# A change to a kernel

A Trainium2 kernel in Tile for eight cores. Each change is traced through the code before it is run; then its result is given, and at the end why.

## The inputs

From the reference program:

~~~python
kernel_name = 'mk_adj_resnorm_d2_adj_r2_ae2b60'
_drawn_inputs = setup_float32
def setup_float32(seed: int=0):
    np.random.seed(seed)
    _w = jnp.asarray
    def _rec_inputs():
        import jax
        import jax.numpy as jnp
        _gk = jax.random.key(0)
        x = -0.000929 + 1 * jax.random.normal(jax.random.fold_in(_gk, 1), (4096, 128), jnp.float32)
        _a = jax.random.bernoulli(jax.random.fold_in(_gk, 2), 0.00390625, (4096, 4096))
        _a = jnp.logical_or(_a, jnp.eye(4096, dtype=bool))
        _af = _a.astype(jnp.float32)
        _af = _af * jax.random.uniform(jax.random.fold_in(_gk, 3), (4096, 4096), jnp.float32, 0.05, 1)
        adj = _af
        return (x, adj)
    x, adj = _rec_inputs()
    def _L0_gnn_setup():
        import jax, jax.numpy as jnp
        import numpy as np
        N = 4096
        H = 128
        key = jax.random.key(0)
        k_x, k_A, k_W = jax.random.split(key, 3)
        x = jax.random.normal(k_x, (N, H), dtype=jnp.float32)
        A = jax.random.uniform(k_A, (N, N), dtype=jnp.float32)
        alpha = jnp.array([0.5], dtype=jnp.float32)
        bound = 1.0 / np.sqrt(H)
        W = jax.random.uniform(k_W, (H, H), dtype=jnp.float32, minval=-bound, maxval=bound)
        b = jnp.zeros((H,), dtype=jnp.float32)
        t = jnp.zeros((1,), dtype=jnp.float32)
        return {'t': t, 'x': x, 'A': A, 'alpha': alpha, 'W': W, 'b': b}
    _L0_gnn_all = _L0_gnn_setup()
    _L0_gnn_in = {k: v for k, v in _L0_gnn_all.items() if k in ('t', 'alpha', 'W', 'b')}
    del _L0_gnn_all
    def _L1_gnn_setup():
        import jax, jax.numpy as jnp
        import numpy as np
        K = 5
        TAU = 0.5
        N = 4096
        IN_DIM = 128
        OUT_DIM = 128
        def _cheb_coeff(k_order: int, tau: float) -> jnp.ndarray:
            ks = jnp.arange(k_order, dtype=jnp.float32)
            x_k = jnp.cos(jnp.pi * (ks + 0.5) / k_order)
            return 2.0 / k_order * jnp.exp(-tau * x_k)
        key = jax.random.key(0)
        k1, k2, k3 = jax.random.split(key, 3)
        x = jax.random.normal(k1, (N, IN_DIM), dtype=jnp.float32)
        laplacian = jax.random.normal(k2, (N, N), dtype=jnp.float32) / np.sqrt(N)
        limit = np.sqrt(6.0 / (IN_DIM + OUT_DIM))
        theta = jax.random.uniform(k3, (K, IN_DIM, OUT_DIM), dtype=jnp.float32, minval=-limit, maxval=limit)
        return {'x': x, 'laplacian': laplacian, 'theta': theta}
    _L1_gnn_all = _L1_gnn_setup()
    _L1_gnn_in = {k: v for k, v in _L1_gnn_all.items() if k in ('theta',)}
    del _L1_gnn_all
    return {'x': x, 'adj': adj, 'L0_gnn_t': _L0_gnn_in['t'], 'L0_gnn_alpha': _L0_gnn_in['alpha'], 'L0_gnn_W': _L0_gnn_in['W'], 'L0_gnn_b': _L0_gnn_in['b'], 'L1_gnn_theta': _L1_gnn_in['theta']}
def setup_float32(seed=0):
    import zlib
    import numpy as np
    out = dict(_drawn_inputs(seed))
    spreads = {'L0_gnn_b': (0.0, 0.1)}
    factors = {}
    for name, (base, spread) in spreads.items():
        noise = np.random.default_rng([zlib.crc32(name.encode()), seed]).standard_normal(out[name].shape)
        drawn = base * np.exp(spread * noise) if base else spread * noise
        out[name] = jnp.asarray(drawn.astype(out[name].dtype))
    for name, factor in factors.items():
        out[name] = (out[name] * factor).astype(out[name].dtype)
    return out
def setup_inputs():
    return {k: jnp.asarray(v).astype(jnp.bfloat16) for k, v in setup_float32(0).items()}
~~~

## The kernel

This version passes the check below.

~~~python
import math
from concourse import bass
from concourse import mybir
NC = 8
P = 128
D = 128
N = 4096
RPC = N // NC
IB = RPC // P
NCH = N // P
K = 5
TAU = 0.5
EPS = 1e-5
BF = mybir.dt.bfloat16
F32 = mybir.dt.float32
ALU = mybir.AluOpType
ACT = mybir.ActivationFunctionType
ENG = mybir.EngineType
def input_shard_spec():
    rows = (("core_a", "core_b", "hbm"), None)
    return {"adj": rows}
NB = 4
CB = NCH // NB
LOADS = "A00 A01 X0 X1 A02 X2 A03 X3 a W t4 b A10 A11 A12 A13 A20 A21 A22 A23 A30 A31 A32 A33 th".split()
COST = {"W": 182, "a": 56, "A": 794, "X": 794, "b": 182, "t4": 182, "th": 728}
FILL = (0, 8, 20, 20)
def split(i):
    return [(0, 2), (2, 4)] if i < 3 else [(0, 2), (2, 3), (3, 4)]
def plan(loads=LOADS, first=10008, own_at=15300):
    arrive, t, idx = {}, first, {}
    for n, l in enumerate(loads):
        c = COST.get(l) or COST[l[0]]
        t += c
        if t > own_at and "own" not in arrive:
            t += 728
            arrive["own"] = t + 1000
        arrive[l] = t + 910
        idx[l] = n
    steps = {}
    def add(name, eng, dur, deps, prio, alloc=False, frees=None, at=0):
        engs = dur if isinstance(dur, dict) else {eng: dur}
        steps[name] = dict(engs=engs, deps=deps, prio=prio, alloc=alloc, frees=frees, at=at)
    PE_V, V_PE, VV = 190, 170, 130
    add(("small",), "v", 140, [], -50, at=arrive["a"])
    add(("xd",), "p", 2800, [], -30)
    add(("xT",), "t", 264, [], 3, alloc=True, at=arrive["own"])
    add(("xTc",), "s", 620, [(("xT",), PE_V), (("small",), VV)], 3, frees=("xT",))
    add(("W",), "t", 66, [], idx["W"], alloc=True, at=arrive["W"])
    add(("Wc",), "s", 158, [(("W",), PE_V)], -60, frees=("W",))
    add(("thp",), "t", 66, [], 6, alloc=True, at=arrive["t4"])
    add(("th4",), "v", 190, [(("thp",), PE_V)], -10, frees=("thp",))
    add(("xm",), "s", 1400, [(("xd",), 0)], 4, at=arrive["own"])
    add(("xs",), "p", 100, [(("xm",), 150)], -10)
    for i in range(IB):
        add(("xn", i), "p", 574, [(("xs",), 100)], -10)
    for k in range(K - 1):
        add(("th", k), "v", 100, [], 50 - k, at=arrive["th"])
    for i in range(IB):
        for t_ in range(IB):
            n = idx[f"A{i}{t_}"]
            at = arrive[f"A{i}{t_}"]
            add(("V", i, t_), "v", 602, [], n, at=at)
        seq = [(h, b) for h in range(len(split(i))) for b in range(NB)]
        for j, (h, b) in enumerate(seq):
            t0, t1 = split(i)[h]
            deps = [(("V", i, t_), V_PE) for t_ in range(t0, t1)]
            if i == 3:
                deps.append((("ab", 0), V_PE))
            if j:
                deps.append((("m", i, *seq[j - 1]), 0))
            add(("m", i, h, b), "t", (264 if t1 - t0 == 2 else 205) + (66 * FILL[b] if i == 0 and h == 0 else 0), deps, 20 * i + t0 + (1 if t1 - t0 == 2 else 0), at=arrive[f"X{b}"] - 66 * (FILL[b] if i == 0 and h == 0 else 0))
        last = ("m", i, *seq[-1])
        c = -100 + i
        add(("deg", i), "t", 800, [(last, 0)], c, alloc=True)
        add(("ab", i), "s", 251, [(last, PE_V), (("small",), VV)], c)
        add(("dg", i), "v", 90, [(("deg", i), PE_V), (("small",), VV)], c, frees=("deg", i))
        add(("i1", i), "v", 70, [(("dg", i), VV)], c + 5)
        add(("i2", i), "v", 75, [(("i1", i), VV)], c + 5)
        add(("i3", i), "v", 70, [(("i2", i), VV)], c + 5)
        add(("w", i), "t", 132, [(("xTc",), V_PE), (("ab", i), V_PE), (("Wc",), V_PE)], c, alloc=True)
        add(("u", i), "v", 263, [(("w", i), PE_V), (("i3", i), VV)], c, frees=("w", i))
        add(("z", i), "v", 202, [(("u", i), VV), (("xn", i), VV)], c)
        add(("zt", i), "t", 66, [(("z", i), V_PE)], c, alloc=True)
        add(("zc", i), "s", 158, [(("zt", i), PE_V)], c, frees=("zt", i))
        add(("e4", i), "t", 66, [(("zc", i), V_PE), (("th4",), V_PE)], c, alloc=True)
        add(("bs", i), "v", 202, [(("z", i), VV)], c)
        add(("ba", i), "v", 75, [(("bs", i), VV)], c)
        add(("sq", i), "s", 188, [(("ba", i), VV)], c)
        add(("rc", i), "v", 75, [(("sq", i), VV)], c)
        add(("ec", i), "s", 260, [(("e4", i), PE_V), (("rc", i), VV)], c, frees=("e4", i))
        add(("ap", i), "p", 763, [(("rc", i), VV)], c + 20)
        add(("x1", i), "t", 66, [(("ap", i), V_PE)], c, alloc=True)
        add(("xc", i), "s", 158, [(("x1", i), PE_V)], c + 20, frees=("x1", i))
        add(("send", 0, i), "p", 150, [(("ec", i), 100)], c)
    pre = [(0, 0), (1, 0), (0, 1), (1, 1), (0, 2), (1, 2), (2, 0), (2, 1)]
    post = [(0, 3), (1, 3), (2, 2), (2, 3), (3, 0), (3, 1), (3, 2), (3, 3)]
    for s in range(4):
        if s == 3:
            pre, post = pre[:6], post[:2] + pre[6:] + post[2:]
        for i in range(IB):
            dep = [(("fin", s - 2, i), V_PE)] if s > 1 else [(("xc", k), V_PE) for k in range(IB)] if s else []
            if s == 0 and i:
                dep = [(("ab", i), V_PE)]
            add(("base", s, i), "t", 66, dep + [(("xc", i), V_PE)] + [(("th", 3 - s), V_PE)], 1000 + 100 * s + 10 + i / 10)
            for g in range(IB):
                o = (pre + post).index((i, g))
                if s == 0:
                    o = g * 3 + i if i < 3 else 12 + g
                o += 10 if o >= 8 else 0
                d = [(("send", s, g), 2250)] + ([(("V", i, t_), V_PE) for t_ in range(IB)] if s == 0 else [])
                for hf in range(2):
                    add(("unit", s, i, g, hf), "t", 264, dep + d, 1000 + 100 * s + o)
            parts = [(("unit", s, i, g, hf), PE_V) for g in range(IB) for hf in range(2)] + [(("base", s, i), PE_V)]
            c = -200 + i
            if s < 3:
                add(("fin", s, i), "v", 263, parts, c)
                add(("send", s + 1, i), "p", 150, [(("fin", s, i), 100)], c)
            else:
                if i < 2:
                    add(("pf", i), "p", 900, [(("fin", 1, i), VV), (("ap", i), VV)], 100 + i, at=0)
                    add(("fin", 3, i), "v", 202, parts + [(("pf", i), VV)], c)
                    add(("fbs", i), "v", 202, [(("fin", 3, i), VV)], c)
                else:
                    add(("res", i), "t", 132, dep + [(("fin", 1, i), V_PE), (("xc", i), V_PE)], 1310)
                    add(("fbs", i), "v", 220, parts + [(("res", i), PE_V)], c)
                add(("fba", i), "v", 75, [(("fbs", i), VV)], c)
                add(("fsq", i), "s", 188, [(("fba", i), VV)], c)
                add(("frc", i), "v", 75, [(("fsq", i), VV)], c)
                add(("fap", i), "v", 256, [(("frc", i), VV)], c)
                add(("fsend", i), "p", 150, [(("fap", i), 100)], c)
    free = {"t": 11900, "v": 9500, "s": 12000, "p": 9500}
    ended, order = {}, []
    banks = {f"tp{k}": 0 for k in range(4)} | {"acc3": 0}
    holds = {}
    todo = dict(steps)
    rank = {n: j for j, n in enumerate(steps)}
    while todo:
        best = None
        for name, st in todo.items():
            if any(d not in ended for d, _ in st["deps"]):
                continue
            ready = max([st["at"]] + [ended[d] + l for d, l in st["deps"]])
            bank = None
            if st["alloc"]:
                avail = [(t, k) for k, t in banks.items() if t is not None]
                if not avail:
                    continue
                t, bank = min(avail)
                ready = max(ready, t)
            elif "acc3" in banks and name[:3] in (("unit", 0, 0), ("base", 0, 0)):
                if banks["acc3"] is None:
                    continue
                ready = max(ready, banks["acc3"])
            for e, dur in st["engs"].items():
                begin = max(ready, free[e])
                if e == "t":
                    dur = dur * 1.62 if begin < 13400 else dur
                key = (begin, st["prio"], begin + dur, rank[name])
                if best is None or key < best[0]:
                    best = (key, name, e, begin, dur, bank)
        _, name, e, begin, dur, bank = best
        ended[name] = free[e] = begin + dur
        st = todo.pop(name)
        if bank:
            banks[bank], holds[name] = None, bank
        elif name[:3] in (("unit", 0, 0), ("base", 0, 0)):
            banks.pop("acc3", None)
        if st["frees"]:
            banks[holds[st["frees"]]] = begin + dur + 150
        order.append((begin, name, e, bank))
    order.sort(key=lambda o: o[0])
    return order, ended
def _coeffs():
    return [2.0 / K * math.exp(-TAU * math.cos(math.pi * (k + 0.5) / K)) for k in range(K)]
def kernel(tc, ins, outs):
    nc = tc.nc
    x, adj = ins["x"], ins["adj"]
    W, bvec, alpha, theta = ins["L0_gnn_W"], ins["L0_gnn_b"], ins["L0_gnn_alpha"], ins["L1_gnn_theta"]
    out = outs[0]
    ck = _coeffs()
    LCH = 16
    with (
        tc.sbuf_pool(name="big", bufs=1) as big,
        tc.sbuf_pool(name="sm", bufs=1) as sm,
        tc.sbuf_pool(name="wk", bufs=4) as wk,
        tc.psum_pool(name="aps", bufs=1) as aps,
        tc.manual_schedule(engines={ENG.PE, ENG.DVE, ENG.Activation, ENG.Pool}),
    ):
        A = [[big.tile([P, 1024], BF, name=f"A{i}_{t}") for t in range(IB)] for i in range(IB)]
        AT = [big.tile([P, NCH // 2, P, 2], BF, name=f"AT{i}") for i in range(IB)]
        XS = [big.tile([P, CB, D], BF, name=f"XS{n}") for n in range(NB)]
        junk = sm.tile([P, D], BF, name="junk")
        x_sb = sm.tile([P, IB, D], BF, name="x_sb")
        w_sb = sm.tile([P, D], BF, name="w_sb")
        b_sb = sm.tile([P, D], BF, name="b_sb")
        a_sb = sm.tile([P, 1], BF, name="a_sb")
        th4_sb = sm.tile([P, D], BF, name="th4_sb")
        th_sb = sm.tile([P, K - 1, D], BF, name="th_sb")
        adj_v = adj[:, :].rearrange("(n i t) (a c) -> i t a n c", n=32, i=IB, a=4)
        x_v = x[:, :].rearrange("(p k) d -> p k d", k=NCH)
        ident = sm.tile([P, P], BF, name="ident")
        warm = sm.tile([P, P], BF, name="warm")
        eps_t = sm.tile([P, 1], F32, name="eps_t")
        sq = sm.tile([P, 1], F32, name="sq")
        nc.vector.memset(warm[:], 0.0)
        nc.gpsimd.memset(ident[:], 0.0)
        nc.gpsimd.affine_select(
            out=ident[:], in_=ident[:], compare_op=ALU.not_equal, fill=1.0, base=0, pattern=[[-1, P]], channel_multiplier=1
        )
        nc.vector.memset(eps_t[:], EPS)
        nc.scalar.activation(out=sq[:], in_=eps_t[:], func=ACT.Sqrt, bias=eps_t[:, 0:1])
        pid = nc.gpsimd.partition_id()
        for l in LOADS:
            if l[0] == "A":
                i, t = int(l[1]), int(l[2])
                nc.sync.dma_start(out=A[i][t][:], in_=adj_v[i, t])
            elif l[0] == "X":
                n = int(l[1])
                nc.sync.dma_start(out=XS[n][:], in_=x_v[:, n * CB : (n + 1) * CB, :])
            elif l == "b":
                nc.sync.dma_start(out=b_sb[:], in_=bvec[:].partition_broadcast(P))
            elif l == "W":
                nc.sync.dma_start(out=w_sb[:], in_=W[:, :])
            elif l == "a":
                nc.sync.dma_start(out=a_sb[:], in_=alpha[:].partition_broadcast(P))
            elif l == "t4":
                nc.sync.dma_start(out=th4_sb[:], in_=theta[K - 1, :, :])
            else:
                nc.sync.dma_start(out=th_sb[:], in_=theta[: K - 1, :, :].rearrange("k d o -> d k o"))
        wps = aps.tile([P, 512], F32, name="tp0", tag="tp0")
        def filler(n):
            for _ in range(n):
                nc.tensor.matmul(out=wps[:, :P], lhsT=warm[:], rhs=warm[:], start=True, stop=True)
        nhalf = sm.tile([P, P], BF, name="nhalf")
        nc.vector.tensor_scalar(out=nhalf[:], in0=ident[:], scalar1=-0.5, scalar2=None, op0=ALU.mult)
        cen = sm.tile([P, P], BF, name="cen")
        nc.vector.tensor_scalar(out=cen[:], in0=ident[:], scalar1=-1.0 / D, scalar2=None, op0=ALU.add)
        ones = sm.tile([P, 1], BF, name="ones")
        nc.vector.memset(ones[:], 1.0)
        xm_t = sm.tile([P, IB], F32, name="xm_t")
        xcen = sm.tile([P, IB, D], F32, name="xcen")
        filler(42)
        a_f = sm.tile([P, 1], F32, name="a_f")
        oma = sm.tile([P, 1], F32, name="oma")
        xoT = sm.tile([P, IB, P], BF, name="xoT")
        eall = [big.tile([P, IB, CB, D], BF, name=f"eall{s}") for s in range(4)]
        yall = [big.tile([P, CB, D], BF, name=f"yall{i}") for i in range(IB)]
        ths = sm.tile([P, K, D], BF, name="ths")
        wT = sm.tile([P, D], BF, name="wT")
        x1b = sm.tile([P, IB, D], BF, name="x1b")
        x1T = sm.tile([P, RPC], BF, name="x1T")
        e = [sm.tile([P, IB, D], BF, name=f"e{s}") for s in range(4)]
        yb = sm.tile([P, IB, D], BF, name="yb")
        out_v = out[:, :].rearrange("(p k i t) d -> i p k (t d)", p=P, k=2, i=IB)
        with tc.collective(
            replica_groups=[list(range(NC))],
            shared_outs=[t[:] for t in yall + eall],
            sems=16 + 4,
        ) as cc:
            sem = cc.sems
            acc = {}
            tmp = {}
            bank = None
            def ps_bf():
                return aps.tile([P, 1024], BF, name=bank, tag=bank)
            def ps_f():
                return aps.tile([P, 512], F32, name=bank, tag=bank)
            def work(name, cols, dt=F32):
                return wk.tile([P, cols], dt, name=name, tag=name)
            def small(e):
                nc.vector.tensor_copy(out=a_f[:], in_=a_sb[:])
                nc.vector.tensor_scalar(out=oma[:], in0=a_sb[:], scalar1=-1.0, scalar2=1.0, op0=ALU.mult, op1=ALU.add)
            def xT(e):
                tmp["xT"] = ps_bf()
                for i in range(IB):
                    nc.tensor.transpose(out=tmp["xT"][:, i * P : (i + 1) * P], in_=x_sb[:, i, :], identity=ident[:])
            def xTc(e):
                nc.scalar.activation(
                    out=xoT[:].rearrange("p i m -> p (i m)"), in_=tmp["xT"][:, : IB * P], func=ACT.Copy, scale=oma[:, 0:1]
                )
            def deg(e, i):
                tmp["deg", i] = ps_f()
                for k in range(NCH):
                    nc.tensor.matmul(out=tmp["deg", i][:, :1], lhsT=chunk(i, k), rhs=ones[:], start=k == 0, stop=k == NCH - 1)
            def V(e, i, t):
                dst = AT[i][:].bitcast(F32).rearrange("p k (n t) u -> p k n (t u)", t=IB)[:, :, :, t]
                src = A[i][t][:].bitcast(F32).rearrange("p (n k) -> p k n", k=NCH // 2)
                tmp["V", i, t] = nc.vector.transpose(out=dst, in_=src)
            def xd(e):
                own_v = x[bass.ds(pid * RPC, RPC), :].rearrange("(n i t) d -> i n t d", n=32, i=IB)
                for i in range(IB):
                    nc.gpsimd.dma_start(out=x_sb[:, i, :], in_=own_v[i])
            def chunk(i, k):
                return AT[i][:, k // 2, :, k % 2]
            def W_(e):
                tmp["W"] = ps_bf()
                nc.tensor.transpose(out=tmp["W"][:, :P], in_=w_sb[:], identity=ident[:])
            def Wc(e):
                nc.scalar.copy(out=wT[:], in_=tmp["W"][:, :P])
            def thp(e):
                tmp["thp"] = ps_f()
                nc.tensor.matmul(out=tmp["thp"][:, :D], lhsT=cen[:], rhs=th4_sb[:], start=True, stop=True)
            def xm(e):
                for i in range(IB):
                    nc.scalar.activation(out=junk[:], in_=x_sb[:, i, :], func=ACT.Identity, accum_out=xm_t[:, i : i + 1])
            def xs(e):
                nc.gpsimd.tensor_scalar(out=xm_t[:], in0=xm_t[:], scalar1=-1.0 / D, scalar2=None, op0=ALU.mult)
            def xn(e, i):
                nc.gpsimd.tensor_scalar(out=xcen[:, i, :], in0=x_sb[:, i, :], scalar1=xm_t[:, i : i + 1], scalar2=None, op0=ALU.add)
            def th4(e):
                nc.vector.tensor_scalar(out=ths[:, 4, :], in0=tmp["thp"][:, :D], scalar1=2.0 * ck[4], scalar2=None, op0=ALU.mult)
            def th(e, k):
                nc.vector.tensor_scalar(out=ths[:, k, :], in0=th_sb[:, k, :], scalar1=ck[k], scalar2=None, op0=ALU.mult)
            def m(e, i, h, b):
                if h == 0 and b == 0:
                    acc[i] = aps.tile([P, 512], F32, name=f"acc{i % 3}", tag=f"acc{i % 3}")
                if i == 0 and h == 0:
                    filler(FILL[b])
                t0, t1 = split(i)[h]
                o = acc[i][:, :P].rearrange("p (n t) -> p n t", t=IB)[:, :, t0:t1]
                for k in range(CB):
                    nc.tensor.matmul(
                        out=o, lhsT=XS[b][:, k, :], rhs=chunk(i, b * CB + k).rearrange("p (n t) -> p n t", t=IB)[:, :, t0:t1],
                        start=(b == 0 and k == 0), stop=(b == NB - 1 and k == CB - 1),
                    )
            def ab(e, i):
                tmp["ab", i] = work("ab", D, BF)
                nc.scalar.activation(out=tmp["ab", i][:], in_=acc[i][:, :P], func=ACT.Copy, scale=a_f[:, 0:1])
            def dg(e, i):
                tmp["dg", i], tmp["inv", i] = work("dg", 1), work("inv", 1)
                nc.vector.tensor_scalar(
                    out=tmp["dg", i][:], in0=tmp["deg", i][:, :1], scalar1=a_f[:, 0:1], scalar2=oma[:, 0:1], op0=ALU.mult, op1=ALU.add
                )
            def i1(e, i):
                d_ = tmp["dg", i][:]
                nc.vector.scalar_tensor_tensor(out=tmp["inv", i][:], in0=d_, scalar=0.0, in1=d_, op0=ALU.is_equal, op1=ALU.add)
            def i2(e, i):
                nc.vector.reciprocal(out=tmp["inv", i][:], in_=tmp["inv", i][:])
            def i3(e, i):
                v_ = tmp["inv", i][:]
                nc.vector.scalar_tensor_tensor(out=v_, in0=tmp["dg", i][:], scalar=0.0, in1=v_, op0=ALU.not_equal, op1=ALU.mult)
            def w(e, i):
                tmp["wp", i] = ps_f()
                nc.tensor.matmul(out=tmp["wp", i][:, :D], lhsT=xoT[:, i, :], rhs=wT[:], start=True, stop=False)
                nc.tensor.matmul(out=tmp["wp", i][:, :D], lhsT=tmp["ab", i][:], rhs=wT[:], start=False, stop=True)
            def u(e, i):
                tmp["u", i] = work("u", D)
                nc.vector.scalar_tensor_tensor(
                    out=tmp["u", i][:], in0=tmp["wp", i][:, :D], scalar=tmp["inv", i][:, 0:1], in1=b_sb[:], op0=ALU.mult, op1=ALU.add
                )
            def z(e, i):
                tmp["z", i] = work("z", D, BF)
                nc.vector.scalar_tensor_tensor(
                    out=tmp["z", i][:], in0=tmp["u", i][:], scalar=0.0, in1=xcen[:, i, :], op0=ALU.max, op1=ALU.add
                )
            def zt(e, i):
                tmp["zp", i] = ps_bf()
                nc.tensor.transpose(out=tmp["zp", i][:, :P], in_=tmp["z", i][:], identity=ident[:])
            def zc(e, i):
                tmp["zT", i] = work("zT", D, BF)
                nc.scalar.copy(out=tmp["zT", i][:], in_=tmp["zp", i][:, :P])
            def bs(e, i, k="z"):
                tmp["st", i] = work("st", 6)
                nc.vector.bn_stats(out=tmp["st", i][:], in_=tmp[k, i][:, :])
            def ba(e, i):
                tmp["mv", i], tmp["rs", i] = work("mv", 2), work("rs", 1)
                nc.vector.bn_aggr(out=tmp["mv", i][:], in_=tmp["st", i][:])
            def sq_(e, i):
                nc.scalar.activation(out=tmp["rs", i][:], in_=tmp["mv", i][:, 1:2], func=ACT.Sqrt, bias=eps_t[:, 0:1])
            def rc(e, i):
                tmp["rc", i] = nc.vector.reciprocal(out=tmp["rs", i][:], in_=tmp["rs", i][:])
            def ap(e, i, k="z", dst=None):
                (nc.vector if e == "v" else nc.gpsimd).tensor_scalar(
                    out=(dst or x1b)[:, i, :], in0=tmp[k, i][:, :], scalar1=tmp["mv", i][:, 0:1], scalar2=tmp["rs", i][:, 0:1],
                    op0=ALU.subtract, op1=ALU.mult,
                )
            def x1(e, i):
                tmp["xp", i] = ps_bf()
                nc.tensor.transpose(out=tmp["xp", i][:, :P], in_=x1b[:, i, :], identity=ident[:])
            def xc(e, i):
                nc.scalar.copy(out=x1T[:, i * P : (i + 1) * P], in_=tmp["xp", i][:, :P])
            def e4(e, i):
                tmp["ep", i] = ps_f()
                nc.tensor.matmul(out=tmp["ep", i][:, :D], lhsT=tmp["zT", i][:], rhs=ths[:, 4, :], start=True, stop=True)
            def ec(eng, i):
                nc.scalar.activation(out=e[0][:, i, :], in_=tmp["ep", i][:, :D], func=ACT.Copy, scale=tmp["rs", i][:, 0:1])
            def send(eng, s, i):
                inc = cc.remote_dma_broadcast_einops(
                    eall[s][:, i, :, :], e[s][:, i, :], remote_sem=sem[s * 4 + i], repeat="R (p c) f -> S (R p) c f", sizes={"c": CB}
                )
                cc.wait_inc(sem[s * 4 + i], inc, acquire=[eall[s][:, i, :, :]])
            group = {}
            def piece(s, i):
                need = 11 if s == 3 and i > 1 else 9
                if (s, i) not in group:
                    tag = f"tp{i}" if s % 2 else f"acc{(3, 1, 2, 0)[i]}"
                    group[s, i] = [aps.tile([P, 512], F32, name=tag, tag=tag), 0]
                group[s, i][1] += 1
                return group[s, i][0][:, :D], group[s, i][1] == 1, group[s, i][1] == need
            def base(eng, s, i):
                o, first, last = piece(s, i)
                nc.tensor.matmul(out=o, lhsT=x1T[:, i * P : (i + 1) * P], rhs=ths[:, 3 - s, :], start=first, stop=last)
            def unit(eng, s, i, g, hf):
                o, first, last = piece(s, i)
                for t in range(4):
                    nc.tensor.matmul(
                        out=o, lhsT=chunk(i, 16 * hf + 4 * g + t), rhs=eall[s][:, g, 4 * hf + t, :],
                        start=first and t == 0, stop=last and t == 3,
                    )
            tt = sm.tile([P, IB, D], F32, name="tt")
            def pf(eng, i):
                nc.gpsimd.tensor_scalar(out=tt[:, i, :], in0=e[2][:, i, :], scalar1=-0.5, scalar2=None, op0=ALU.mult)
                nc.gpsimd.tensor_tensor(out=tt[:, i, :], in0=tt[:, i, :], in1=x1b[:, i, :], op=ALU.add)
            def fin(eng, s, i):
                a = group[s, i][0][:, :D]
                if s == 0:
                    nc.vector.tensor_scalar(out=e[1][:, i, :], in0=a, scalar1=2.0, scalar2=None, op0=ALU.mult)
                elif s == 1:
                    nc.vector.scalar_tensor_tensor(out=e[2][:, i, :], in0=a, scalar=2.0, in1=e[0][:, i, :], op0=ALU.mult, op1=ALU.subtract)
                elif s == 2:
                    nc.vector.scalar_tensor_tensor(out=e[3][:, i, :], in0=e[1][:, i, :], scalar=-0.5, in1=a, op0=ALU.mult, op1=ALU.add)
                else:
                    tmp["z2", i] = work("z2", D)
                    nc.vector.tensor_tensor(out=tmp["z2", i][:], in0=tt[:, i, :], in1=a, op=ALU.add)
            def res(eng, i):
                for lhsT, rhs in [(x1T[:, i * P : (i + 1) * P], ident[:]), (nhalf[:], e[2][:, i, :])]:
                    o, first, last = piece(3, i)
                    nc.tensor.matmul(out=o, lhsT=lhsT, rhs=rhs, start=first, stop=last)
            def fbs(eng, i):
                if i > 1:
                    tmp["z2", i] = group[3, i][0][:, :D]
                bs(eng, i, "z2")
            def fsend(eng, i):
                inc = cc.remote_dma_broadcast_einops(
                    yall[i][:], yb[:, i, :], remote_sem=sem[16 + i], repeat="R (p c) f -> S (R p) c f", sizes={"c": CB}
                )
                cc.wait_inc(sem[16 + i], inc, acquire=[yall[i][:]])
                nc.sync.dma_start(out=out_v[i], in_=yall[i][:].rearrange("p (k t) d -> p k (t d)", k=2))
            emit = {
                "small": small, "xT": xT, "xTc": xTc, "deg": deg, "V": V, "xd": xd, "W": W_, "Wc": Wc, "th4": th4, "th": th, "m": m,
                "ab": ab, "dg": dg, "i1": i1, "i2": i2, "i3": i3, "w": w, "u": u, "z": z,
                "bs": bs, "ba": ba, "sq": sq_, "rc": rc, "frc": rc, "zt": zt, "zc": zc, "thp": thp, "xm": xm, "xs": xs, "xn": xn, "ap": ap, "x1": x1, "xc": xc, "e4": e4, "ec": ec,
                "send": send, "base": base, "unit": unit, "pf": pf, "fin": fin, "fsend": fsend,
                "fbs": fbs, "res": res, "fba": ba, "fsq": sq_,
                "fap": lambda eng, i: ap(eng, i, "z2", yb),
            }
            for _, (name, *args), eng, bank in plan()[0]:
                emit[name](eng, *args)
~~~

## The check

Each version is built for the chip and then run in the instruction-level simulator with its race detector on. The run must end, and the outputs must be finite and agree with the reference within bounds. A version can fail by a data race, a semaphore race, a deadlock, NaN or inf, wrong values, a read of memory that it has not written, or a refusal by the build. The simulator fills memory that was never written with NaN and refuses most reads of bytes that still belong to an earlier tile. Tile gives a tile its slot at its first write; tiles of one tag take their slots in the order in which the code first writes them, while other ready work may be reordered; a deadlock over slots is found when the kernel is built.

## Change 1, to the kernel above

~~~diff
--- before.py
+++ after.py
@@ -48,13 +48,13 @@
     add(("W",), "t", 66, [], idx["W"], alloc=True, at=arrive["W"])
     add(("Wc",), "s", 158, [(("W",), PE_V)], -60, frees=("W",))
     add(("thp",), "t", 66, [], 6, alloc=True, at=arrive["t4"])
-    add(("th4",), "v", 190, [(("thp",), PE_V)], -10, frees=("thp",))
+    add(("th4",), "s", 250, [(("thp",), PE_V)], -10, frees=("thp",))
     add(("xm",), "s", 1400, [(("xd",), 0)], 4, at=arrive["own"])
     add(("xs",), "p", 100, [(("xm",), 150)], -10)
     for i in range(IB):
         add(("xn", i), "p", 574, [(("xs",), 100)], -10)
     for k in range(K - 1):
-        add(("th", k), "v", 100, [], 50 - k, at=arrive["th"])
+        add(("th", k), "s", 240, [], 50 - k, at=arrive["th"])
     for i in range(IB):
         for t_ in range(IB):
             n = idx[f"A{i}{t_}"]
@@ -73,10 +73,10 @@
         c = -100 + i
         add(("deg", i), "t", 800, [(last, 0)], c, alloc=True)
         add(("ab", i), "s", 251, [(last, PE_V), (("small",), VV)], c)
-        add(("dg", i), "v", 90, [(("deg", i), PE_V), (("small",), VV)], c, frees=("deg", i))
-        add(("i1", i), "v", 70, [(("dg", i), VV)], c + 5)
+        add(("dg", i), "v" if i == 3 else "s", 186, [(("deg", i), PE_V), (("small",), VV)], c, frees=("deg", i))
+        add(("i1", i), *(("v", 70) if i == 3 else ("p", 182)), [(("dg", i), VV)], c + 5)
         add(("i2", i), "v", 75, [(("i1", i), VV)], c + 5)
-        add(("i3", i), "v", 70, [(("i2", i), VV)], c + 5)
+        add(("i3", i), *(("v", 70) if i == 3 else ("p", 182)), [(("i2", i), VV)], c + 5)
         add(("w", i), "t", 132, [(("xTc",), V_PE), (("ab", i), V_PE), (("Wc",), V_PE)], c, alloc=True)
         add(("u", i), "v", 263, [(("w", i), PE_V), (("i3", i), VV)], c, frees=("w", i))
         add(("z", i), "v", 202, [(("u", i), VV), (("xn", i), VV)], c)
@@ -308,9 +308,9 @@
             def xn(e, i):
                 nc.gpsimd.tensor_scalar(out=xcen[:, i, :], in0=x_sb[:, i, :], scalar1=xm_t[:, i : i + 1], scalar2=None, op0=ALU.add)
             def th4(e):
-                nc.vector.tensor_scalar(out=ths[:, 4, :], in0=tmp["thp"][:, :D], scalar1=2.0 * ck[4], scalar2=None, op0=ALU.mult)
+                nc.scalar.activation(out=ths[:, 4, :], in_=tmp["thp"][:, :D], func=ACT.Copy, scale=2.0 * ck[4])
             def th(e, k):
-                nc.vector.tensor_scalar(out=ths[:, k, :], in0=th_sb[:, k, :], scalar1=ck[k], scalar2=None, op0=ALU.mult)
+                nc.scalar.activation(out=ths[:, k, :], in_=th_sb[:, k, :], func=ACT.Copy, scale=ck[k])
             def m(e, i, h, b):
                 if h == 0 and b == 0:
                     acc[i] = aps.tile([P, 512], F32, name=f"acc{i % 3}", tag=f"acc{i % 3}")
@@ -328,17 +328,24 @@
                 nc.scalar.activation(out=tmp["ab", i][:], in_=acc[i][:, :P], func=ACT.Copy, scale=a_f[:, 0:1])
             def dg(e, i):
                 tmp["dg", i], tmp["inv", i] = work("dg", 1), work("inv", 1)
-                nc.vector.tensor_scalar(
-                    out=tmp["dg", i][:], in0=tmp["deg", i][:, :1], scalar1=a_f[:, 0:1], scalar2=oma[:, 0:1], op0=ALU.mult, op1=ALU.add
-                )
+                if e == "v":
+                    nc.vector.tensor_scalar(
+                        out=tmp["dg", i][:], in0=tmp["deg", i][:, :1], scalar1=a_f[:, 0:1], scalar2=oma[:, 0:1], op0=ALU.mult, op1=ALU.add
+                    )
+                else:
+                    nc.scalar.activation(
+                        out=tmp["dg", i][:], in_=tmp["deg", i][:, :1], func=ACT.Identity, scale=a_f[:, 0:1], bias=oma[:, 0:1]
+                    )
             def i1(e, i):
                 d_ = tmp["dg", i][:]
-                nc.vector.scalar_tensor_tensor(out=tmp["inv", i][:], in0=d_, scalar=0.0, in1=d_, op0=ALU.is_equal, op1=ALU.add)
+                eng = nc.vector if e == "v" else nc.gpsimd
+                eng.tensor_scalar(out=tmp["inv", i][:], in0=d_, scalar1=0.0, scalar2=d_[:, 0:1], op0=ALU.is_equal, op1=ALU.add)
             def i2(e, i):
                 nc.vector.reciprocal(out=tmp["inv", i][:], in_=tmp["inv", i][:])
             def i3(e, i):
                 v_ = tmp["inv", i][:]
-                nc.vector.scalar_tensor_tensor(out=v_, in0=tmp["dg", i][:], scalar=0.0, in1=v_, op0=ALU.not_equal, op1=ALU.mult)
+                eng = nc.vector if e == "v" else nc.gpsimd
+                eng.tensor_scalar(out=v_, in0=tmp["dg", i][:], scalar1=0.0, scalar2=v_[:, 0:1], op0=ALU.not_equal, op1=ALU.mult)
             def w(e, i):
                 tmp["wp", i] = ps_f()
                 nc.tensor.matmul(out=tmp["wp", i][:, :D], lhsT=xoT[:, i, :], rhs=wT[:], start=True, stop=False)
~~~

### Trace

1. The hunks in order.
 - Plan, `th4`: engine "v" to "s", cost 250. It reads the `thp` PSUM tile, writes `ths[:, 4, :]` and still frees the `thp` bank.
 - Plan, `th` k=0..3: "v" to "s", cost 240; `th_sb` to `ths[:, k, :]`.
 - Plan, `dg`/`i1`/`i3`: for i<3 they go to "s"/"p"/"p"; for i=3 all three stay on "v". `dg` costs 186. Tags `dg`, `inv`; bank of `deg`.
 - Bodies of `th4` and `th`: ScalarE `Copy` with an immediate scale.
 - Body of `dg`: for "s", `Identity` with `scale=a_f[:, 0:1], bias=oma[:, 0:1]`.
 - Bodies of `i1` and `i3`: `scalar_tensor_tensor` becomes `tensor_scalar` with `scalar2` a [P,1] pointer, on VectorE or GpSimd.

2. Do the changed `add` calls bind properly? The signature is `add(name, eng, dur, deps, prio, ...)`. `*(("v", 70) if i == 3 else ("p", 182))` fills `eng` and `dur`; the deps list and `c + 5` follow. For `dg` the conditional expression is one positional argument and 186 the next. The steps are emitted by `emit[name](eng, *args)`, so `e` is "s", "p" or "v". In `dg`, `i1` and `i3` the parameter `e` shadows the list `e`, and the test `e == "v"` compares strings. Closed by the signature.

3. Arithmetic of `dg`. Before: deg·a_f + oma. After, ACTIVATE gives func(scale·in + bias) = a_f·deg + oma with Identity; the Trainium skill states this as a fused affine before the function. The scale and bias are [128,1] float32 tiles written by `small`. `dg` keeps `(("small",), VV)` in its deps, so `small` is emitted first. The output is `work("dg", 1)`, float32 in SBUF. Equal apart from rounding.

4. Arithmetic of `i1` and `i3`. Old `i1`: (d == 0) + d. New: `scalar1=0.0`, `op0=ALU.is_equal`, then `op1=ALU.add` with `scalar2=d_[:, 0:1]`: the same on one column. Old `i3`: (dg != 0)·v. New: (dg != 0) times `v_[:, 0:1]`, also the same. For dg=0, `i1` gives 1, `i2` gives 1, `i3` gives 0, so no infinity appears. `th4` multiplies by 2·ck[4] and `th` by ck[k], as before; `Copy` with bias unset adds nothing.

5. Are the operands legal for the engines? GpSimd cannot touch PSUM. `i1` and `i3` read `tmp["dg", i]` and `tmp["inv", i]`, both from `wk`, an SBUF pool. The PSUM reads (`deg`, `thp`) go to ScalarE, which reads PSUM at any dtype. Pointer scalars on GpSimd's `tensor_scalar` already appear in `xn` and, as a pair, in `ap`. The mixture of immediate `scalar1` and pointer `scalar2` is new here; the Trainium skill says a scalar operand may be an fp32 immediate or a [P,1] operand, and only two pointers must share a dtype. That is VectorE wording; for GpSimd the skill does not say more. All of these are float32. Nothing printed forbids the form.

6. Is the in-place `i3` safe, with `out=v_` and scalar `v_[:, 0:1]`? Each partition has exactly one element, and its result needs that scalar, so its write cannot precede the read. On GpSimd core k owns partitions 16k..16k+15, and every operand is on the output's partition, so no core reads another core's bytes. Between engines the chain for i=0 is ACT `dg` → Pool `i1` → DVE `i2` → Pool `i3` → DVE `u`; each pair shares a tracked tile, so Tile emits the waits. For i=3, `i3` reads on VectorE what `i2` just wrote on VectorE. The skill warns that this is stale without a semaphore, and Tile places that wait from the overlap.

7. Slots in `wk`: `bufs=4`; tags `dg` and `inv` have one tile per i, four in all, so none is reused. `inv` is named in `dg` and first written in `i1`, before `i2` reads it. No unwritten read.

8. Can the new plan disorder the code? `order.sort` goes by begin time, and each step begins no earlier than its deps' end plus lag, with positive durations. Hence producers are emitted before consumers on every engine, and in-order queues form no cycle from data alone.

9. Filler matmuls use `wps`, tag `tp0`, so the last filler must be emitted before another `tp0` tile. Arrivals: X2 at 14772+910=15682; own after t=16294 is 17294; X3 at 17088+910=17998. `m(0,0,3)` has `at` = 17998−1320 = 16678, and its PE predecessor `m(0,0,2)` starts near 14520 and lasts 264+1320, ending near 16104. `xT` may not begin before 17294, W 18236, thp 18418. All alloc steps come after the last filler. The changed steps start no earlier than thp, so this part is identical to before.

10. Banks through a slower `dg` chain. The allocator holds tp0..tp3 and acc3. Could `w(i)` hold a bank while waiting for `i3`, whose `deg(i)` has none? `deg(i)` depends only on `last`, while `w(i)` needs `ab`, which ends at least 190+251 later; at the same priority `deg` comes first when a bank is open. Held tiles then drain: deg by `dg`, w by `u`, zt by `zc`, e4 by `ec`, x1 by `xc`, none needing a further allocation that is not already made. `bank` for `dg` is None, and the freed bank reopens 150 after its new end on "s".

11. The s=1 groups take `tp{i}` outside the bank accounting. Danger: `base(1, i)` emitted before `e4(3)`, which would then wait for a tile held until `fin(1, i)`. `base(1)` depends on every `xc`. `xc(3)` follows z, bs, ba, sq, rc, then `ap` of 763 on Pool and `x1`. `e4(3)` needs only z, `zt` 66, `zc` 158 and the early `th4`, with priority −97. It is emitted well ahead. A longer chain before `z` shifts both alike. The s=0 groups keep their `ab` deps and tags acc3,1,2,0.

12. ACT now carries `th`, blocked until the last load. Those loads are on the sync queue and need nothing from ACT. `base(s,i)` keeps dep `("th", 3 - s)`, so `ths` rows are written before they are read. Pool now carries `i1`/`i3` between `ap` and sends. Every core emits the same order, so even a blocking `wait_inc` on a send waits for sends placed identically on peers. Whether it blocks is not printed. Semaphore indices s*4+i and 16+i are unchanged.

13. Weighing: no step yields a certain fault. The riskiest new access is Pool's `i3`, reading `v_` as pointer and overwriting it between two VectorE steps; the tracked `inv` tile and the single column close it. Residual risk is the builder's view of the mixed scalars and a shifted bank order. The forecast is a pass.

Verdict before the run: it passes the check (chance of passing: 89 in 100).

### Result

The version was refused by the build.

~~~text
AssertionError: tensor_scalar on nc.gpsimd: op0=not_equal and op1=mult must each be one of bypass, add, subtract, mult, max, min, is_equal, is_gt, is_ge, is_le, is_lt, the Pool engine's TENSOR_SCALAR op set (neuron-cc: NCC_IXCG966 "Instruction engine check failed (Pool)"; a bit-vector op pair is a Vector-engine-only form there, NCC_IBIR766). not_equal and the bit-vector ops run on nc.vector.tensor_scalar; divide, pow, mod and abs_max on neither engine's tensor_scalar
~~~

## Trying a fix

The message refuses a `tensor_scalar` on `nc.gpsimd` with `op0=not_equal` and `op1=mult`: `not_equal` is outside the printed Pool set. Only `i3` has that pair. The change's plan line for `i3` gives engine "p" for i<3, so `e == "v"` is false and `eng` becomes `nc.gpsimd`. `i1` uses `is_equal` and `add`, both in the set. A repair that keeps `i3` on Pool must give 0 where `dg` is 0, and otherwise keep the reciprocal. With `mult` twice, `dg * v_ * v_` does this: a zero `dg` gives 0·1·1 = 0, and a nonzero one, of either sign, gives (dg·v)·v, which is v up to rounding. `is_gt` would zero a negative `dg`. For i=3, VectorE may keep `not_equal`.

~~~diff
--- before.py
+++ after.py
@@ -345,6 +345,10 @@
             def i3(e, i):
                 v_ = tmp["inv", i][:]
-                eng = nc.vector if e == "v" else nc.gpsimd
-                eng.tensor_scalar(out=v_, in0=tmp["dg", i][:], scalar1=0.0, scalar2=v_[:, 0:1], op0=ALU.not_equal, op1=ALU.mult)
+                if e == "v":
+                    nc.vector.tensor_scalar(out=v_, in0=tmp["dg", i][:], scalar1=0.0, scalar2=v_[:, 0:1], op0=ALU.not_equal, op1=ALU.mult)
+                else:
+                    nc.gpsimd.tensor_scalar(
+                        out=v_, in0=tmp["dg", i][:], scalar1=v_[:, 0:1], scalar2=v_[:, 0:1], op0=ALU.mult, op1=ALU.mult
+                    )
             def w(e, i):
                 tmp["wp", i] = ps_f()
~~~

Both Pool operations are now in the printed set, and two float32 pointer scalars on Pool already occur in `ap`. The product adds only float32 rounding before bf16 stages. The message about `i3` implies that the earlier `i1` on Pool was accepted. The output still overlaps its scalar operand, one element per partition, which is the main new risk. The plan's order and its bank choices are untouched by the patch, but no complete build has tested them, so a slot fault could still appear. Chance of passing: 88 in 100.

The patched version passed the check.

The run confirms that Pool accepts `i3` with `mult` twice and that the outputs agree; the patched version was not run on a chip. The patch cures the fault and keeps every move of the change. It gives up the exact zero test of `not_equal` for i<3: the product adds float32 rounding. No other place needs mending. The run did not try a zero or negative `dg` separately; for those the tries rest on arithmetic.

## Why change 1 failed

The rule that decides the case is that a Pool `tensor_scalar` takes its two ops from Pool's own set, which is narrower than VectorE's. The list of allowed ops comes from the message. In the kernel before the change, the comparison in `i3` was protected by standing on `nc.vector` for every i.

On a chip. The build refuses this version, so no program exists and nothing reaches a chip.

The trace in hindsight. Step 5 went wrong. It asked whether the operands were legal for GpSimd, checking memory space, dtype and the mix of an immediate with a pointer scalar, and ended "Nothing printed forbids the form." It never tested the ALU ops, so it assumed that an op VectorE accepts is accepted by Pool. Step 4 wrote the comparison of `i3` as (dg != 0), without naming `not_equal`, only to confirm the arithmetic.

In the kernel before the change, the GpSimd `tensor_scalar` calls use only `mult`, `add` and `subtract`; its one `not_equal` on GpSimd is in `affine_select`, a different instruction. That marks the op as new for the instruction, though the list itself must be known.

Step 13 named Pool's `i3` as the riskiest access, but for the overwrite of `v_`, and named the "mixed scalars" and a shifted bank order as the residual risk. The patched version passed with the same mix in `i1` on Pool and with the overwrite of `v_` still in place, so neither was the fault. Its sentence that no step yields a certain fault, and the forecast of a pass, were false because the op pair in `i3` alone is refused.

To carry over. When a `tensor_scalar` moves from VectorE to GpSimd, check each of `op0` and `op1` against the Pool engine's own op set, apart from memory, dtype and arithmetic; `not_equal` is outside it while `is_equal` is inside.
